# A change to a kernel

A Trainium2 kernel in Tile for eight cores. Each change is traced through the code before it is run; then its result is given, and at the end why.

## The inputs

From the reference program:

~~~python
kernel_name = 'mk_seq_postln_d1_jaxref_r4_5ff36b'
~~~

The reference program's inputs, by name, type and shape, before any split over the cores:

~~~text
L0_attn_x: bfloat16 [8, 512, 256]
L0_attn_W_disp: bfloat16 [256, 256]
L0_attn_W_val: bfloat16 [256, 256]
L0_attn_rel_pos_emb: bfloat16 [64, 16]
L0_attn_strain_fused_w: bfloat16 [32, 16]
L0_attn_strain_fused_b: bfloat16 [32]
L0_attn_pos_proj_w: bfloat16 [16, 16]
L0_attn_bond_out_w: bfloat16 [1, 16]
L0_attn_damage_out_w: bfloat16 [1, 16]
L0_attn_damage_out_b: bfloat16 [1]
L0_attn_c_proj_w: bfloat16 [256, 256]
L0_ffn_W1: bfloat16 [1024, 256]
L0_ffn_b1: bfloat16 [1024]
L0_ffn_W2: bfloat16 [256, 1024]
L0_ffn_b2: bfloat16 [256]
~~~

## The kernel

This version passes the check below.

~~~python
import concourse.bass as bass
from concourse import mybir
A = mybir.ActivationFunctionType
O = mybir.AluOpType
X = mybir.AxisListType.X
ENG = mybir.EngineType
F32 = mybir.dt.float32
BF = mybir.dt.bfloat16
T = 512
PAD = 64
TP = T + PAD
DG = 16
CHUNKS = [(0, 256, 4), (256, 128, 8), (384, 128, 8)]
EPS = 1e-5
T0 = 6.0
LAT = 0.13
RINGS = {"psu": 2, "lb": 1, "ld": 1, "misc": 2, "U": 3, "V": 2, "t_": 2, "L": 1, "E": 1, "H": 1, "WT": 1, "at": 2}
def input_shard_spec():
    return {"L0_attn_x": (("core_a", "core_b", "hbm"), None, None)}
def view(ap, off, dims):
    return bass.AP(ap.tensor, ap.offset + off, [list(ap.ap[0])] + [list(d) for d in dims])
class Node:
    def __init__(self, eng, cost, fn, deps, pri, after, alloc, use):
        self.eng, self.cost, self.fn, self.pri, self.after = eng, cost, fn, pri, after
        self.deps = [d for d in deps if d is not None]
        self.alloc = alloc
        self.users = {a: [self] for a in alloc}
        self.end = None
        for tag, owner in use:
            owner.users[tag].append(self)
            self.deps.append(owner)
class Plan:
    def __init__(self):
        self.nodes = []
        self.fill = self.last = None
    def add(self, eng, cost, fn, deps=(), pri=0.0, after=0.0, alloc=(), use=()):
        n = Node(eng, cost, fn, deps, pri, after, alloc, use)
        self.nodes.append(n)
        return n
    def emit(self, free):
        rings = {t: [] for t in RINGS}
        todo = {}
        for n in self.nodes:
            todo.setdefault(n.eng, []).append(n)
        left = len(self.nodes)
        while left:
            best = None
            for eng, ns in todo.items():
                cand = []
                for n in ns:
                    t = max(n.after, free[eng])
                    ok = True
                    for d in n.deps:
                        if d.end is None:
                            ok = False
                            break
                        t = max(t, d.end + (LAT if d.eng != eng else 0.06))
                    if not ok:
                        continue
                    for tag in n.alloc:
                        ring = rings[tag]
                        if len(ring) >= RINGS[tag]:
                            for u in ring[-RINGS[tag]].users[tag]:
                                if u.end is None:
                                    ok = False
                                    break
                                t = max(t, u.end + (LAT if u.eng != eng else 0))
                        if not ok:
                            break
                    if ok:
                        cand.append((t, n))
                if not cand:
                    continue
                t0 = min(c[0] for c in cand)
                t, n = min((c for c in cand if c[0] <= t0 + 0.15), key=lambda c: (c[1].pri, c[0]))
                if best is None or t < best[0]:
                    best = (t, n)
            t, n = best
            gap = t - free[n.eng]
            if n.eng == "PE" and gap > 0.3 and self.fill is not None and self.last.end is not None:
                self.fill(int(gap * 0.75 / 0.11))
            n.fn()
            n.end = t + n.cost
            free[n.eng] = n.end
            for tag in n.alloc:
                rings[tag].append(n)
            todo[n.eng].remove(n)
            left -= 1
        return max(free.values())
def kernel(tc, ins, outs):
    nc = tc.nc
    with (
        tc.sbuf_pool(name="const", bufs=1) as cp,
        tc.sbuf_pool(name="work", bufs=2) as wp,
        tc.psum_pool(name="pu", bufs=2) as pu,
        tc.psum_pool(name="pl", bufs=1) as pl,
        tc.psum_pool(name="pm", bufs=2) as pm,
        tc.manual_schedule(engines={ENG.PE, ENG.Activation, ENG.DVE, ENG.Pool}),
    ):
        body(tc, nc, ins, outs[0], cp, wp, pu, pl, pm)
def body(tc, nc, ins, out, cp, wp, pu, pl, pm):
    x_d = ins["L0_attn_x"]
    NC = len(CHUNKS)
    plan = Plan()
    PE, ACT, DVE, POOL, SP = "PE", "ACT", "DVE", "POOL", "SP"
    def misc(shape, dt, name):
        return pm.tile(shape, dt, name=name, tag="misc")
    warm = cp.tile([1, 2], F32, name="warm")
    nc.vector.memset(warm[:], 0.0)
    fill = cp.tile([128, 512], BF, name="fill")
    nc.vector.memset(fill[:], 0.0)
    xn = cp.tile([128, 4, 256], BF, name="xn")
    xr = x_d[0].rearrange("(a p) c -> p a c", p=128)
    wf = cp.tile([32, 16], BF, name="wf")
    wd = cp.tile([128, 2, 256], BF, name="wd")
    rel = cp.tile([64, 16], BF, name="rel")
    pw = cp.tile([16, 16], BF, name="pw")
    vec = cp.tile([128, 5], BF, name="vec")
    sb = ins["L0_attn_strain_fused_b"][:]
    db = ins["L0_attn_damage_out_b"][:]
    wb_ = ins["L0_attn_bond_out_w"][0]
    wd_ = ins["L0_attn_damage_out_w"][0]
    nc.scalar.dma_start(out=wd[:], in_=ins["L0_attn_W_disp"].rearrange("(g p) c -> p g c", p=128))
    nc.sync.dma_start(out=wf[:], in_=ins["L0_attn_strain_fused_w"][:, :])
    nc.sync.dma_start(out=xn[:, 0:2, :], in_=xr[:, 0:2, :])
    nc.scalar.activation(warm[:, 0:1], warm[:, 0:1], A.Gelu)
    for j in (1, 0):
        nc.sync.dma_start(out=vec[:, j : j + 1], in_=bass.AP(sb.tensor, sb.offset + 16 * j, [[0, 8], [1, 16], [1, 1]]))
    nc.sync.dma_start(out=rel[:], in_=ins["L0_attn_rel_pos_emb"][:, :])
    nc.sync.dma_start(out=pw[:], in_=ins["L0_attn_pos_proj_w"][:, :])
    for j, t in ((2, wb_), (3, wd_)):
        nc.sync.dma_start(out=vec[:, j : j + 1], in_=bass.AP(t.tensor, t.offset, [[0, 8], [1, 16], [1, 1]]))
    nc.sync.dma_start(out=vec[:, 4:5], in_=bass.AP(db.tensor, db.offset, [[0, 128], [1, 1]]))
    nc.sync.dma_start(out=xn[:, 2:4, :], in_=xr[:, 2:4, :])
    wv = cp.tile([128, 2, 256], BF, name="wv")
    nc.sync.dma_start(out=wv[:], in_=ins["L0_attn_W_val"].rearrange("(g p) c -> p g c", p=128))
    w1 = cp.tile([128, 8, 256], BF, name="w1")
    nc.sync.dma_start(out=w1[:], in_=ins["L0_ffn_W1"].rearrange("(a p) c -> p a c", p=128))
    w2 = cp.tile([128, 2, 1024], BF, name="w2")
    nc.sync.dma_start(out=w2[:], in_=ins["L0_ffn_W2"].rearrange("(a p) f -> p a f", p=128))
    cw = cp.tile([128, 2, 256], BF, name="cw")
    nc.sync.dma_start(out=cw[:], in_=ins["L0_attn_c_proj_w"].rearrange("(g p) c -> p g c", p=128))
    b1r = cp.tile([4, 2, 128], BF, name="b1r")
    nc.sync.dma_start(out=b1r[:], in_=ins["L0_ffn_b1"].rearrange("(b a c) -> a b c", a=4, b=2))
    b2r = cp.tile([1, 256], BF, name="b2r")
    nc.sync.dma_start(out=b2r[:], in_=ins["L0_ffn_b2"].rearrange("(a c) -> a c", a=1))
    ident = cp.tile([128, 128], BF, name="ident")
    nc.gpsimd.memset(ident[:], 1.0)
    hm = cp.tile([128, 8], BF, name="hm")
    nc.gpsimd.memset(hm[:], 1.0)
    nc.gpsimd.affine_select(ident[:], ident[:], [[-1, 128]], O.is_equal, 0.0, base=0, channel_multiplier=1)
    nc.gpsimd.affine_select(hm[:], hm[:], [[-16, 8]], O.is_ge, 0.0, base=0, channel_multiplier=1)
    nc.gpsimd.affine_select(hm[:], hm[:], [[16, 8]], O.is_ge, 0.0, base=15, channel_multiplier=-1)
    nident = cp.tile([128, 128], BF, name="nident")
    nc.gpsimd.memset(nident[:], -1.0)
    nc.gpsimd.affine_select(nident[:], nident[:], [[-1, 128]], O.is_equal, 0.0, base=0, channel_multiplier=1)
    xT = cp.tile([128, 2, TP], BF, name="xT")
    Pb = cp.tile([128, 2, TP], BF, name="Pb")
    Pd = cp.tile([128, 2, TP], BF, name="Pd")
    Pe = cp.tile([128, 2, T], BF, name="Pe")
    nc.vector.memset(Pb[:, :, 0:PAD], 0.0)
    nc.vector.memset(Pd[:, :, 0:PAD], 0.0)
    WO = cp.tile([128, 2, 4, 32], BF, name="WO")
    nc.vector.memset(WO[:], 0.0)
    onec = cp.tile([128, 1], BF, name="onec")
    nc.vector.memset(onec[:], 1.0)
    ones1 = cp.tile([1, 128], BF, name="ones1")
    nc.vector.memset(ones1[:], 1.0)
    ind4 = ident[0:4, 0:4]
    mhalf = cp.tile([128, 1], F32, name="mhalf")
    nc.vector.memset(mhalf[:], -0.5)
    onf = cp.tile([128, 128], F32, name="onf")
    nc.vector.memset(onf[:], 1.0)
    def filler(cnt, n=256):
        for _ in range(cnt):
            nc.tensor.matmul(idle[0][:, 0:n], fill[:, 0:128], fill[:, 0:n], start=True, stop=True)
    idle = [pl.tile([128, 512], F32, name="ld", tag="ld")]
    filler(6)
    wfr = cp.tile([32, 8, 16], BF, name="wfr")
    nc.vector.tensor_copy(wfr[:], view(wf[:], 0, [[0, 8], [1, 16]]))
    pf = misc([128, 32], F32, "pf")
    nc.tensor.matmul(pf[:], wfr[:].rearrange("p a b -> p (a b)"), ident[0:32, 0:32], start=True, stop=True)
    bd = cp.tile([128, 2, 8, 16], BF, name="bd")
    for ty in (1, 0):
        nc.vector.tensor_tensor(
            bd[:, ty], view(pf[:], ty * 16, [[0, 8], [1, 16]]), view(hm[:], 0, [[1, 8], [0, 16]]), O.mult
        )
    WcT = cp.tile([128, 2, 2, 2, 128], BF, name="WcT")
    def combine_pe(ty, ct):
        ps = misc([128, 2, 128], F32, "psw")
        for g in range(2):
            nc.tensor.matmul(
                ps[:, g], wd[:, g, ct * 128 : (ct + 1) * 128], bd[:, ty].rearrange("p b c -> p (b c)"),
                start=True, stop=True,
            )
        return ps
    def combine_out(ty, ct, ps, copy):
        copy(WcT[:, ty, ct], ps[:])
    vecf = cp.tile([128, 5], F32, name="vecf")
    def turn_x_pe(a0, ct):
        ps = misc([128, 256], BF, "psx")
        for a in range(2):
            nc.tensor.transpose(ps[:, a * 128 : (a + 1) * 128], xn[:, a0 + a, ct * 128 : (ct + 1) * 128], ident[:])
        return ps
    def turn_x_out(a0, ct, ps, copy):
        copy(xT[:, ct, PAD + a0 * 128 : PAD + a0 * 128 + 256], ps[:])
    def project_pe(a0, ty, g):
        c0 = PAD + a0 * 128
        ps = misc([128, 256], F32, "psp")
        for ct in range(2):
            nc.tensor.matmul(ps[:], WcT[:, ty, ct, g], xT[:, ct, c0 : c0 + 256], start=ct == 0, stop=ct == 1)
        return ps
    def project_out(a0, ty, g, ps, copy):
        c0 = PAD + a0 * 128
        copy((Pd if ty else Pb)[:, g, c0 : c0 + 256], ps[:])
    def project_bias(a0):
        c0 = PAD + a0 * 128
        nc.vector.tensor_scalar(
            Pe[:, :, a0 * 128 : a0 * 128 + 256], Pd[:, :, c0 : c0 + 256], vecf[:, 1:2], None, O.subtract
        )
    two = (nc.scalar.copy, nc.vector.tensor_copy)
    pss = [combine_pe(1, ct) for ct in range(2)]
    for ct in range(2):
        combine_out(1, ct, pss[ct], two[ct])
    pss = [turn_x_pe(0, ct) for ct in range(2)]
    for ct in range(2):
        turn_x_out(0, ct, pss[ct], two[1 - ct])
    nc.vector.tensor_copy(vecf[:, 1:2], vec[:, 1:2])
    pss = [project_pe(0, 1, g) for g in range(2)]
    for g in range(2):
        project_out(0, 1, g, pss[g], two[g])
    project_bias(0)
    idr = cp.tile([16, 8, 16], BF, name="idr")
    relT = cp.tile([16, 64], BF, name="relT")
    pwT = cp.tile([16, 128], BF, name="pwT")
    pos = cp.tile([128, 64], F32, name="pos")
    def rel_pe():
        ps = misc([16, 64], BF, "psr")
        nc.tensor.transpose(ps[:], rel[:], ident[0:64, 0:64])
        return ps
    def rel_out(ps):
        nc.vector.tensor_copy(relT[:], ps[:])
    def pw_pe():
        ps = misc([16, 128], F32, "psr2")
        nc.tensor.matmul(ps[:], pw[:], idr[:].rearrange("p a b -> p (a b)"), start=True, stop=True)
        return ps
    def pw_out(ps):
        nc.vector.tensor_copy(pwT[:], ps[:])
    def pos_pe():
        ps = misc([128, 64], F32, "psr3")
        nc.tensor.matmul(ps[:], pwT[:], relT[:], start=True, stop=True)
        return ps
    def pos_out(ps):
        nc.vector.tensor_copy(vecf[:, 0:1], vec[:, 0:1])
        nc.vector.tensor_scalar(pos[:], ps[:], vecf[:, 0:1], None, O.add)
    g0b = cp.tile([128, 1], F32, name="g0b")
    g0d = cp.tile([128, 1], F32, name="g0d")
    hbd = cp.tile([128, 1], F32, name="hbd")
    Gb = [cp.tile([128, DG, 2, 256], BF, name=f"Gb{i}") for i in range(2)]
    Gd = [cp.tile([128, DG, 2, 256], BF, name=f"Gd{i}") for i in range(2)]
    for i in range(2):
        for u in range(4):
            d0 = 16 * i + 4 * u
            if d0:
                for G in (Gb, Gd):
                    nc.gpsimd.memset(G[i][:, 4 * u : 4 * u + 4, :, 0:d0], 0.0)
    mW = cp.tile([2, 2, 16], BF, name="mW")
    nc.gpsimd.memset(mW[:], 0.0)
    nc.gpsimd.affine_select(mW[:], mW[:], [[-1, 2], [0, 16]], O.not_equal, 1.0, base=0, channel_multiplier=1)
    mR = wp.tile([2, 64, 32], BF, name="mR", tag="WT", bufs=1)
    Zs = {}
    for w in sorted({n // 8 for _, n, _ in CHUNKS}):
        Zs[w] = cp.tile([128, w * (w + 64)], BF, name=f"Z{w}")
    VP = [cp.tile([96, 8, 256], BF, name=f"VP{i}") for i in range(2)]
    vt = cp.tile([128, 4, 256], BF, name="vt")
    Sel = cp.tile([128, 8, 2, 128], BF, name="Sel")
    pmask = cp.tile([128, 2], F32, name="pmask")
    def edge_mask():
        nc.gpsimd.memset(mR[:], 0.0)
        nc.gpsimd.affine_select(mR[:], mR[:], [[-1, 64], [1, 32]], O.is_ge, -1e30, base=0, channel_multiplier=32)
    def clear_z(w):
        nc.gpsimd.memset(Zs[w][:], 0.0)
    def make_sel():
        nc.gpsimd.memset(VP[0][0:64, 0:2], 0.0)
        nc.gpsimd.memset(Sel[:], 1.0)
        nc.gpsimd.affine_select(
            Sel[:], Sel[:], [[-16, 8], [-8, 2], [-1, 8], [0, 16]], O.is_equal, 0.0, base=0, channel_multiplier=1
        )
    def small_vectors():
        nc.vector.tensor_copy(vecf[:, 2:5], vec[:, 2:5])
        nc.vector.tensor_scalar(hbd[:], vecf[:, 4:5], 0.5, None, O.mult)
        for ty in range(2):
            nc.vector.tensor_scalar(
                view(WO[:], ty * 128, [[40, 4], [1, 8]]), view(hm[:], 0, [[0, 4], [1, 8]]),
                vecf[:, 2 + ty : 3 + ty], None, O.mult,
            )
        nc.vector.tensor_reduce(pmask[:], view(hm[:], 0, [[1, 2], [2, 4]]), X, O.add)
    def pair(cost_pe, fpe, cost_dve, fdve, deps=(), pri=0.0, after=0.0):
        box = []
        a = plan.add(PE, cost_pe, lambda: box.append(fpe()), deps, pri, after, alloc=["misc"])
        return plan.add(DVE, cost_dve, lambda: fdve(box[0]), (), pri, use=[("misc", a)])
    n_idr = plan.add(DVE, 0.1, lambda: nc.vector.tensor_copy(idr[:], view(ident[0:16, :], 0, [[0, 8], [1, 16]])),
                     pri=0)
    n_comb = [
        pair(0.25, lambda ct=ct: combine_pe(0, ct), 0.33, lambda ps, ct=ct: combine_out(0, ct, ps, nc.vector.tensor_copy),
             pri=T0 - 4)
        for ct in range(2)
    ]
    n_rel = pair(0.2, rel_pe, 0.1, rel_out, pri=T0 - 3.8)
    n_pw = pair(0.2, pw_pe, 0.2, pw_out, [n_idr], T0 - 3.6)
    n_pos = [pair(0.2, pos_pe, 0.3, pos_out, [n_rel, n_pw], T0 - 3)]
    n_pos += [
        pair(0.45, lambda g=g: project_pe(0, 0, g), 0.33, lambda ps, g=g: project_out(0, 0, g, ps, nc.vector.tensor_copy),
             n_comb, T0 - 3.2)
        for g in range(2)
    ]
    n_small = plan.add(DVE, 0.6, small_vectors, pri=T0 + 6, after=6.0)
    n_mask = plan.add(POOL, 4.2, edge_mask, pri=T0 + 2)
    n_sel = plan.add(POOL, 5.0, make_sel, pri=T0 + 30)
    n_clear = {w: plan.add(POOL, 2.0, lambda w=w: clear_z(w), pri=T0 + 28) for w in Zs}
    xdone = [
        pair(0.25, lambda ct=ct: turn_x_pe(2, ct), 0.2,
             lambda ps, ct=ct: turn_x_out(2, ct, ps, nc.vector.tensor_copy), pri=T0 + 8, after=T0 + 2)
        for ct in range(2)
    ]
    pdone = [
        pair(0.3, lambda ty=ty, g=g: project_pe(2, ty, g), 0.33,
             lambda ps, ty=ty, g=g: project_out(2, ty, g, ps, nc.vector.tensor_copy), xdone, T0 + 18)
        for ty in range(2) for g in range(2)
    ]
    pdone.append(plan.add(DVE, 0.22, lambda: project_bias(2), pdone, T0 + 20))
    wvT = cp.tile([128, 2, 256], BF, name="wvT")
    cwT = cp.tile([128, 2, 2, 256], BF, name="cwT")
    def turn_w(src, ct):
        ps = misc([128, 256], BF, "pst")
        for g in range(2):
            nc.tensor.transpose(ps[:, g * 128 : (g + 1) * 128], src[:, g, ct * 128 : (ct + 1) * 128], ident[:])
        return ps
    def cw_out(ps, ct):
        for e in range(2):
            nc.vector.tensor_scalar(cwT[:, ct, e], ps[:], pmask[:, e : e + 1], None, O.mult)
    n_wv = [
        pair(0.25, lambda ct=ct: turn_w(wv, ct), 0.2, lambda ps, ct=ct: nc.vector.tensor_copy(wvT[:, ct], ps[:]),
             pri=T0 + 18, after=T0 + 4)
        for ct in range(2)
    ]
    n_cw = [
        pair(0.25, lambda ct=ct: turn_w(cw, ct), 0.7, lambda ps, ct=ct: cw_out(ps, ct), [n_small], T0 + 40, T0 + 6)
        for ct in range(2)
    ]
    def values_pe(a):
        ps = misc([128, 256], F32, "psv")
        for ct in range(2):
            nc.tensor.matmul(
                ps[:], xT[:, ct, PAD + a * 128 : PAD + a * 128 + 128], wvT[:, ct], start=ct == 0, stop=ct == 1
            )
        return ps
    n_val = [
        pair(0.3, lambda a=a: values_pe(a), 0.35, lambda ps, a=a: nc.vector.tensor_copy(vt[:, a], ps[:]),
             n_wv + (xdone if a >= 2 else []), T0 + 22)
        for a in range(4)
    ]
    def windows(ci):
        t0, n, _ = CHUNKS[ci]
        w = n // 8
        for c in range(8):
            base = t0 + c * w - 64
            s0 = max(0, base)
            while s0 < base + w + 64:
                s1 = min(base + w + 64, (s0 // 128 + 1) * 128)
                p0 = s0 % 128
                nc.sync.dma_start(out=VP[ci % 2][s0 - base : s1 - base, c], in_=vt[p0 : p0 + s1 - s0, s0 // 128])
                s0 = s1
    ab = cp.tile([128, 2], F32, name="ab")
    th = cp.tile([128, 2], F32, name="th")
    nth = cp.tile([128, 2], F32, name="nth")
    W1T = cp.tile([128, 2, 1024], BF, name="W1T")
    W2T = cp.tile([128, 8, 256], BF, name="W2T")
    def magnitude(j, i):
        w = (w1, w2)[j]
        nc.vector.tensor_reduce(
            ab4[:, j, i : i + 1], w[:].rearrange("p a c -> p (a c)")[:, i * 512 : (i + 1) * 512], X, O.add,
            apply_absolute_value=True,
        )
    ab4 = cp.tile([128, 2, 4], F32, name="ab4")
    def thresholds_pe():
        ps = misc([128, 2], F32, "psab")
        nc.tensor.matmul(ps[:], onf[:], ab[:], start=True, stop=True)
        return ps
    def thresholds_out(ps):
        nc.vector.tensor_scalar(th[:], ps[:], 1.0 / (1024 * 256), 1e-8, O.mult, O.max)
        nc.vector.tensor_scalar(th[:], th[:], 0.5, None, O.mult)
        nc.vector.tensor_scalar(nth[:], th[:], -1.0, None, O.mult)
    Q = {}
    def quantize(j, step):
        w = (w1, w2)[j][:].rearrange("p a c -> p (a c)")
        if step == 0:
            Q["a"] = wp.tile([128, 2048], BF, name="qa", tag="E", bufs=1)
            Q["b"] = wp.tile([128, 2048], BF, name="qb", tag="H", bufs=1)
            nc.vector.tensor_scalar(Q["a"][:], w, th[:, j : j + 1], None, O.is_gt)
        elif step == 1:
            nc.vector.tensor_scalar(Q["b"][:], w, nth[:, j : j + 1], None, O.is_lt)
        else:
            nc.vector.tensor_tensor(w, Q["a"][:], Q["b"][:], O.subtract)
    mags = [
        plan.add(DVE, 0.6, lambda j=j, i=i: magnitude(j, i), pri=T0 + 6 + 1.5 * (4 * j + i), after=T0 + 3 + 2 * j)
        for j in range(2) for i in range(4)
    ]
    n_ab = plan.add(DVE, 0.1, lambda: nc.vector.tensor_reduce(ab[:], ab4[:], X, O.add), mags, T0 + 18)
    n_th = pair(0.3, thresholds_pe, 0.4, thresholds_out, [n_ab], T0 + 18)
    n_q = []
    for j in range(2):
        q0 = plan.add(DVE, 0.75, lambda j=j: quantize(j, 0), [n_th] + n_q[-1:], T0 + 26, alloc=["E", "H"])
        q1 = plan.add(DVE, 0.75, lambda j=j: quantize(j, 1), [], T0 + 26, use=[("H", q0)])
        n_q.append(plan.add(DVE, 1.2, lambda j=j: quantize(j, 2), [q1], T0 + 26, use=[("E", q0), ("H", q0)]))
    def turn_w1(ct, f4):
        ps = misc([128, 512], BF, "pst")
        for f in range(4):
            nc.tensor.transpose(ps[:, f * 128 : (f + 1) * 128], w1[:, f4 * 4 + f, ct * 128 : (ct + 1) * 128], ident[:])
        return ps
    def turn_w2(f2):
        ps = misc([128, 2, 256], BF, "pst")
        for f in range(2):
            for dt_ in range(2):
                ft = f2 * 2 + f
                nc.tensor.transpose(ps[:, f, dt_ * 128 : (dt_ + 1) * 128], w2[:, dt_, ft * 128 : (ft + 1) * 128], ident[:])
        return ps
    n_w1 = [
        pair(0.5, lambda ct=ct, f4=f4: turn_w1(ct, f4), 0.35,
             lambda ps, ct=ct, f4=f4: nc.vector.tensor_copy(W1T[:, ct, f4 * 512 : (f4 + 1) * 512], ps[:]),
             [n_q[0]], T0 + 50)
        for ct in range(2) for f4 in range(2)
    ]
    n_w2 = [
        pair(0.5, lambda f2=f2: turn_w2(f2), 0.35,
             lambda ps, f2=f2: nc.vector.tensor_copy(W2T[:, f2 * 2 : f2 * 2 + 2], ps[:]), [n_q[1]], T0 + 60)
        for f2 in range(4)
    ]
    units = [(ci, j, u) for ci, (t0, n, du) in enumerate(CHUNKS) for j in range(64 // DG) for u in range(DG // du)]
    Us, Ls, PMs, S = {}, {}, {}, {}
    due = T0
    wait_g = {}
    seg_nodes = {}
    gelu_nodes = {}
    every = cp.tile([128, 8, 4, 256], BF, name="every")
    def add_unit(ci, j, u):
        nonlocal due
        t0, n, du = CHUNKS[ci]
        k0 = du * u
        d0 = j * DG + k0
        lo = max(0, d0 - t0)
        m = n - lo
        c0 = PAD + t0 + lo
        f = 1 if d0 == 0 else 0
        kd = 256 // n
        nv = du // (2 * kd)
        gb = Gb[j % 2][:, :, :, 0:n]
        gd = Gd[j % 2][:, :, :, 0:n]
        frac = m / n
        key = (ci, j, u)
        start = key == units[0]
        pdeps = pdone if t0 >= 256 else []
        bdeps = pdone if t0 >= 256 else n_pos[1:]
        gdeps = wait_g.get(j % 2, [])
        def bond_sub():
            U = Us[key] = wp.tile([128, du, 2, n], BF, name="U", bufs=3)
            nc.vector.tensor_tensor(
                U[:, f:, :, lo:n],
                view(Pb[:], c0 - d0 - f, [[-1, du - f], [TP, 2], [1, m]]),
                view(Pb[:], c0, [[0, du - f], [TP, 2], [1, m]]),
                O.subtract,
            )
        def bond_add():
            U = Us[key]
            for k in range(f, du):
                d = d0 + k
                nc.vector.tensor_scalar(U[:, k, :, lo:n], U[:, k, :, lo:n], pos[:, 63 - d : 64 - d], None, O.add)
        def bond_act():
            U = Us.pop(key)
            nc.scalar.activation(gb[:, k0 + f : k0 + du, :, lo:n], U[:, f:, :, lo:n], A.Gelu)
            if start:
                nc.scalar.activation(g0b[:], pos[:, 63:64], A.Gelu)
        b1 = plan.add(DVE, 0.07 + 1.07 * frac, bond_sub, bdeps, due - 4, alloc=["U"])
        b2 = plan.add(DVE, du * (0.06 + n * frac / 1930), bond_add, n_pos[:1], due - 4, use=[("U", b1)])
        deps = list(gdeps)
        mine = []
        box = {}
        def dmg_pe(v):
            ps = box[v] = pu.tile([128, 2, kd, 2, n], F32, name="psu")
            fv = f if v == 0 else 0
            for neg in range(2):
                for b in range(2):
                    d = d0 + (2 * v + b) * kd
                    fb = fv if b == 0 else 0
                    if fb == kd:
                        continue
                    rhs = (
                        view(Pe[:], c0 - PAD, [[0, kd - fb], [T, 2], [1, m]]) if neg
                        else view(Pd[:], c0 - d - fb, [[-1, kd - fb], [TP, 2], [1, m]])
                    )
                    nc.tensor.matmul(
                        ps[:, b, fb:, :, lo:n], (nident if neg else ident)[:], rhs, start=neg == 0, stop=neg == 1
                    )
        def dmg_act(v):
            ps = box.pop(v)
            fv = f if v == 0 else 0
            pv = ps[:].rearrange("p b k g t -> p (b k) g t")
            ka = k0 + 2 * v * kd
            nc.scalar.activation(gd[:, ka + fv : ka + 2 * kd, :, lo:n], pv[:, fv:, :, lo:n], A.Gelu)
            if start and v == 0:
                nc.scalar.activation(g0d[:], vecf[:, 1:2], A.Gelu)
        pooled = len(gelu_nodes) >= 2
        kv = nv * kd
        def pool_sub():
            V = box["V"] = wp.tile([128, kv, 2, n], BF, name="V")
            d = d0 + du - kv
            nc.gpsimd.tensor_tensor(
                V[:, :, :, lo:n],
                view(Pd[:], c0 - d, [[-1, kv], [TP, 2], [1, m]]),
                view(Pe[:], c0 - PAD, [[0, kv], [T, 2], [1, m]]),
                O.subtract,
            )
        def pool_act():
            nc.scalar.activation(gd[:, k0 + du - kv : k0 + du, :, lo:n], box.pop("V")[:, :, :, lo:n], A.Gelu)
        acts = []
        for v in range(nv // 2 if pooled else nv):
            p = plan.add(PE, 1.06 * frac, lambda v=v: dmg_pe(v), pdeps, due - 2 + 0.9 * v, alloc=["psu"])
            a = plan.add(ACT, 0.05 + 0.855 * frac, lambda v=v: dmg_act(v), deps, due + 0.9 * v - (1 if start else 0),
                         use=[("psu", p)])
            acts.append(a)
        if pooled:
            p = plan.add(POOL, 0.06 + 1.96 * frac, pool_sub, pdeps, due - 4, alloc=["V"])
            acts.append(plan.add(ACT, 0.09 + 0.855 * frac, pool_act, deps, due + 0.9, use=[("V", p)]))
        a = plan.add(ACT, 0.09 + 1.71 * frac, bond_act, deps + [b2], due + 1, use=[("U", b1)])
        acts.append(a)
        gz = S.get("g0")
        if f:
            for G, g0, d in ((gd, g0d, acts[0]), (gb, g0b, acts[-1])):
                acts.append(plan.add(
                    POOL, 0.6, lambda G=G, g0=g0: nc.gpsimd.tensor_copy(G[:, 0], view(g0[:], 0, [[0, 2], [0, n]])),
                    [d] if start else gdeps + [gz], due - 30,
                ))
        if start:
            S["g0"] = acts[nv]
        gelu_nodes[key] = acts
        due += 0.2 + 3.43 * frac
    acc = {}
    def add_contract(ci, j, lo, hi, si, deps):
        t0, n, du = CHUNKS[ci]
        w = n // 8
        nd = hi - lo
        gb = Gb[j % 2][:, :, :, 0:n]
        gd = Gd[j % 2][:, :, :, 0:n]
        edge = t0 == 0
        box = {}
        def con(ty):
            G = (gb, gd)[ty]
            dst = box[ty] = pl.tile([128, nd, w], F32, name=("lb", "ld")[ty], tag=("lb", "ld")[ty])
            masked = edge and ty == 0
            if masked:
                nc.tensor.matmul(
                    dst[0:32], mW[:].rearrange("p a b -> p (a b)"), mR[:, j * DG + lo : j * DG + hi, :],
                    start=True, stop=False, tile_position=(0, 0),
                )
            for k in range(4):
                for q in range(4):
                    e, g = k // 2, k % 2
                    c = 2 * q + e
                    nc.tensor.matmul(
                        dst[32 * q : 32 * q + 32], WO[:, ty, k], G[:, lo:hi, g, c * w : (c + 1) * w],
                        start=k == 0 and not (masked and q == 0), stop=k == 3, tile_position=(0, 32 * q),
                    )
        def tanh():
            box["t"] = wp.tile([128, nd, w], F32, name="t_", bufs=2)
            nc.scalar.activation(box["t"][:], box[1][:], A.Tanh, bias=hbd[:], scale=0.5)
        def stt():
            if si == 0:
                Ls[ci] = wp.tile([128, 64, w], F32, name="L", bufs=1)
                PMs[ci] = wp.tile([128, 5, w], F32, name="PM")
            L = Ls[ci][:, j * DG + lo : j * DG + hi, :]
            nc.vector.scalar_tensor_tensor(L, box["t"][:], -5.0, box[0][:], O.mult, O.add)
        def pmax():
            L = Ls[ci][:, j * DG + lo : j * DG + hi, :]
            nc.vector.tensor_reduce(PMs[ci][:, si], L.rearrange("p d i -> p i d"), X, O.max)
        cost = 0.27 * 4 * nd * w / 512
        deps = deps + [n_small] + S.get("con", [])
        c1 = plan.add(PE, cost, lambda: con(1), deps, due, alloc=["ld"])
        c0 = plan.add(PE, cost, lambda: con(0), deps + ([n_mask] if edge else []), due + 0.1, alloc=["lb"])
        S["con"] = [c1, c0]
        t = plan.add(ACT, 0.15 + nd * w / 1150, tanh, [], due - 8, alloc=["t_"], use=[("ld", c1)])
        if si == 0:
            s = plan.add(DVE, 0.07 + nd * w / 950, stt, [], due, alloc=["L"], use=[("lb", c0), ("t_", t)])
            S["L", ci] = s
        else:
            s = plan.add(DVE, 0.07 + nd * w / 950, stt, [], due, use=[("lb", c0), ("t_", t), ("L", S["L", ci])])
        m = plan.add(DVE, 0.07 + nd * w / 950, pmax, [s], due, use=[("L", S["L", ci])])
        seg_nodes.setdefault(ci, []).append(m)
        return [c1, c0]
    def open_collective(ci):
        t0, n, _ = CHUNKS[ci]
        a0, nt = t0 // 128, n // 128
        dst = every[:, :, a0 : a0 + nt, :].rearrange("p r a c -> p r (a c)")
        ctx = tc.collective(replica_groups=[list(range(8))], shared_outs=[dst], sems=1)
        S["cc"] = (ctx, ctx.__enter__(), dst)
    def add_norm(src, dst, pe, base, deps=()):
        box = {}
        def stats():
            stt = wp.tile([128, 6], F32, name="stt", bufs=4)
            nc.vector.bn_stats(stt[:], src())
            mv = box["mv"] = wp.tile([128, 2], F32, name="mv", bufs=4)
            nc.vector.bn_aggr(mv[:], stt[:])
            va = box["va"] = wp.tile([128, 1], F32, name="va", bufs=4)
            nc.vector.tensor_scalar(va[:], mv[:, 1:2], EPS, None, O.add)
        def root():
            rs = box["rs"] = wp.tile([128, 1], F32, name="rs", bufs=4)
            nc.gpsimd.tensor_tensor(rs[:], box["va"][:], mhalf[:], O.pow)
        def apply():
            nc.vector.tensor_scalar(dst(), src(), box["mv"][:, 0:1], box["rs"][:], O.subtract, O.mult)
        s = plan.add(DVE, 0.73, stats, deps, base, use=[("misc", pe)])
        r = plan.add(POOL, 0.52, root, [s], base)
        return plan.add(DVE, 0.45, apply, [r], base, use=[("misc", pe)])
    prev_pv = {}
    def add_attend(ci):
        t0, n, _ = CHUNKS[ci]
        w = n // 8
        nt = n // 128
        ctile = 128 // w
        kk = w + 64
        last = ci == NC - 1
        base = due - 20
        Z, vp = Zs[w], VP[ci % 2]
        Zv = Z[:].rearrange("p (i s) -> p i s", s=kk)
        B = {}
        halves = 2 if last else 1
        hw = w // halves
        def peak():
            B["mx"] = wp.tile([128, w], F32, name="mx")
            ns = len(seg_nodes[ci])
            nc.vector.tensor_reduce(B["mx"][:], PMs[ci][:, 0:ns].rearrange("p j i -> p i j"), X, O.max)
        def shift(h):
            if h == 0:
                B["E"] = wp.tile([128, 64, w], BF, name="E", bufs=1)
            sl = slice(h * hw, (h + 1) * hw)
            (nc.vector if last else nc.gpsimd).tensor_tensor(
                B["E"][:, :, sl], Ls[ci][:, :, sl], view(B["mx"][:], h * hw, [[0, 64], [1, hw]]), O.subtract
            )
        def expo(h):
            nc.scalar.activation(
                view(Z[:], 64 + h * hw * (kk + 1), [[-1, 64], [kk + 1, hw]]), B["E"][:, :, h * hw : (h + 1) * hw], A.Exp
            )
            if h == halves - 1:
                nc.scalar.activation(warm[:, 0:1], warm[:, 1:2], A.Gelu)
        pk = plan.add(DVE, 0.15, peak, seg_nodes[ci], base)
        eng, rate = (DVE, 930) if last else (POOL, 510)
        sh, ex = [], []
        for h in range(halves):
            if h == 0:
                s = plan.add(eng, 0.1 + 64 * hw / rate, lambda: shift(0), [pk], base, alloc=["E"], use=[("L", S["L", ci])])
            else:
                s = plan.add(eng, 0.1 + 64 * hw / rate, lambda h=h: shift(h), [pk, sh[0]], base, use=[("E", sh[0]), ("L", S["L", ci])])
            sh.append(s)
        for h in range(halves):
            deps = [sh[h], n_clear[w]]
            ex.append(plan.add(
                ACT, 0.1 + 64 * hw / 1150 + (1.4 if h == 0 else 0) + (1.4 if h == halves - 1 else 0),
                lambda h=h: expo(h), deps, base, use=[("E", sh[0])],
            ))
        wt_owner = None
        turned = []
        def turn_pe(b):
            if b == 0:
                B["WT"] = wp.tile([kk, w, 128], BF, name="WT", bufs=1)
            ps = B["tp", b] = misc([128, 8, 128], BF, "psz")
            for i in range(8):
                nc.tensor.transpose(ps[0:kk, i], Zv[:, b * 8 + i], ident[:])
        def turn_out(b):
            nc.vector.tensor_copy(B["WT"][:, b * 8 : b * 8 + 8], B.pop(("tp", b))[0:kk])
        for b in range(w // 8):
            e = ex[b * 8 // hw]
            if b == 0:
                p = wt_owner = plan.add(PE, 0.55, lambda: turn_pe(0), [e, n_mask], base, alloc=["WT", "misc"])
            else:
                p = plan.add(PE, 0.55, lambda b=b: turn_pe(b), [e], base, alloc=["misc"], use=[("WT", wt_owner)])
            turned.append(plan.add(DVE, 0.62, lambda b=b: turn_out(b), [], base, use=[("misc", p), ("WT", wt_owner)]))
        def sums():
            B["SM"] = misc([128, w], F32, "SM")
            for i in range(w):
                nc.tensor.matmul(B["SM"][:, i : i + 1], B["WT"][:, i], onec[0:kk], start=True, stop=True)
        def recip():
            B["rc"] = wp.tile([128, w], BF, name="rc")
            with nc.allow_low_precision(reason="row scale, multiplied into a bf16 product"):
                nc.vector.reciprocal(B["rc"][:], B.pop("SM")[:])
        sm = plan.add(PE, 0.03 * w, sums, turned, base + 0.1, alloc=["misc"], use=[("WT", wt_owner)])
        rc = plan.add(DVE, 0.17, recip, [], base, use=[("misc", sm)])
        proj_done = []
        x1s = B["x1"] = []
        norm1 = []
        x1t_done = []
        def weigh(tt, ft):
            AT = B["AT", tt, ft] = misc([128, 2, 128], F32, "AT")
            for cl in range(ctile):
                c = tt * ctile + cl
                for q in range(4):
                    hp = ft * 4 + q
                    nc.tensor.matmul(
                        AT[32 * q : 32 * q + 32, :, cl * w : (cl + 1) * w], vp[0:kk, c, hp * 32 : hp * 32 + 32],
                        view(B["WT"][:], c * 16 + 2 * hp, [[1, 2], [128, w]]),
                        start=True, stop=True, tile_position=(0, 32 * q),
                    )
        def spread(tt):
            RT = B["RT", tt] = misc([128, 2, 128], F32, "RT")
            for ft in range(2):
                for cl in range(ctile):
                    nc.tensor.matmul(
                        RT[:, ft, cl * w : (cl + 1) * w], Sel[:, tt * ctile + cl, ft], B["rc"][:], start=True, stop=True
                    )
        def spread_out(tt):
            rr = B["rr", tt] = wp.tile([128, 2, 128], F32, name="rr")
            (nc.scalar.copy if last else nc.vector.tensor_copy)(rr[:], B.pop(("RT", tt))[:])
        def scale(tt, ft):
            if ft == 0:
                B["at", tt] = wp.tile([128, 2, 2, 128], BF, name="at")
            nc.vector.tensor_tensor(
                B["at", tt][:, ft], B.pop(("AT", tt, ft))[:], view(B["rr", tt][:], 128 * ft, [[0, 2], [1, 128]]), O.mult
            )
        def proj_x(tt):
            ps = B["psy", tt] = misc([128, 256], F32, "psy")
            nc.tensor.matmul(ps[:], ident[:], xn[:, t0 // 128 + tt], start=True, stop=False)
        def proj(tt):
            at = B["at", tt]
            for ft in range(2):
                for e in range(2):
                    nc.tensor.matmul(
                        B["psy", tt][:], at[:, ft, e], cwT[:, ft, e], start=False, stop=ft == 1 and e == 1
                    )
        def x1_tile(tt):
            if tt == 0:
                B["x1"] = wp.tile([128, nt, 256], BF, name="x1")
                B["x1T"] = wp.tile([128, 2, n], BF, name="x1T")
            return B["x1"][:, tt]
        def x1_turn(tt):
            ps = B["pt", tt] = misc([128, 256], BF, "psx1")
            for ct in range(2):
                nc.tensor.transpose(ps[:, ct * 128 : (ct + 1) * 128], B["x1"][:, tt, ct * 128 : (ct + 1) * 128], ident[:])
        def x1_turn_out(tt):
            nc.vector.tensor_copy(
                B["x1T"][:, :, tt * 128 : (tt + 1) * 128], B.pop(("pt", tt))[:].rearrange("p (a b) -> p a b", a=2)
            )
        win = S["win", ci]
        pvs = []
        sc_prev = prev_pv.get("scale", [])
        for tt in range(nt):
            b = base + tt * 0.5
            rt = plan.add(PE, 0.03 * 2 * ctile + 0.1, lambda tt=tt: spread(tt), [rc, n_sel], b, alloc=["misc"])
            ro = plan.add(ACT if last else DVE, 0.33, lambda tt=tt: spread_out(tt), [], b, use=[("misc", rt)])
            av = plan.add(PE, 0.03 * 4 * ctile, lambda tt=tt: weigh(tt, 0), [win, ro] + turned + sc_prev, b,
                          alloc=["misc"], use=[("WT", wt_owner)])
            sc = plan.add(DVE, 0.34, lambda tt=tt: scale(tt, 0), [ro], b, alloc=["at"], use=[("misc", av)])
            av1 = plan.add(PE, 0.03 * 4 * ctile, lambda tt=tt: weigh(tt, 1), [av], b, alloc=["misc"],
                           use=[("WT", wt_owner)])
            sc1 = plan.add(DVE, 0.34, lambda tt=tt: scale(tt, 1), [ro], b, use=[("at", sc), ("misc", av1)])
            sc_prev = [sc1]
            pvs += [av, av1]
            px = plan.add(PE, 0.15, lambda tt=tt: proj_x(tt), [av1 if last else sc1], b, alloc=["misc"])
            py = px
            pj = plan.add(PE, 0.6, lambda tt=tt: proj(tt), n_cw, b, use=[("at", sc), ("at", sc), ("misc", px)])
            pj.deps.append(sc1)
            norm1.append(pj)
            nrm = add_norm(lambda tt=tt: B["psy", tt][:], lambda tt=tt: x1_tile(tt), py, b, norm1[-2:])
            norm1.append(nrm)
            xt = plan.add(PE, 0.25, lambda tt=tt: x1_turn(tt), [nrm], b, alloc=["misc"])
            x1t_done.append(plan.add(DVE, 0.2, lambda tt=tt: x1_turn_out(tt), [], b, use=[("misc", xt)]))
        prev_pv["scale"] = sc_prev
        prev_pv[ci] = pvs
        nf = 4
        def ffn1_bias(f0):
            ps = B["ph", f0] = pu.tile([128, nf, n], F32, name="psh", tag="psu")
            if f0 == 0:
                B["H"] = wp.tile([128, 8, n], BF, name="H", bufs=1)
            fb = 512 // n
            for f in range(0, nf, fb):
                nc.tensor.matmul(
                    ps[:, f : f + fb], b1r[:, f0 // 4], view(ind4, f, [[1, fb], [0, n]]), start=True, stop=False
                )
        def ffn1(f0):
            ps = B["ph", f0]
            for f in range(nf):
                fs = slice((f0 + f) * 128, (f0 + f + 1) * 128)
                for ct in range(2):
                    nc.tensor.matmul(
                        ps[:, f], W1T[:, ct, fs], B["x1T"][:, ct], start=False, stop=ct == 1 and (f + 1) * n % 512 == 0
                    )
        def ffn1_act(f0):
            nc.scalar.activation(B["H"][:, f0 : f0 + nf], B.pop(("ph", f0))[:], A.Gelu)
        def ffn2_bias(tt):
            ps = B["pso", tt] = misc([128, 256], F32, "pso")
            nc.tensor.matmul(ps[:], ones1[:, 0:128], b2r[:], start=True, stop=False)
            nc.tensor.matmul(ps[:], ident[:], B["x1"][:, tt], start=False, stop=False)
        def ffn2(tt):
            for f in range(8):
                nc.tensor.matmul(
                    B["pso", tt][:], B["H"][:, f, tt * 128 : (tt + 1) * 128], W2T[:, f], start=False, stop=f == 7
                )
        def y_tile(tt):
            if tt == 0:
                B["y"] = wp.tile([128, nt, 256], BF, name="y")
            return B["y"][:, tt]
        hs = []
        h_owner = None
        for f0 in range(0, 8, nf):
            b = base + 2 + 0.1 * f0
            pc = 1.2 if n == 256 else 0.9
            early = [turned[-1]] if last else x1t_done + n_w1
            if f0 == 0:
                p = h_owner = plan.add(PE, pc / 2, lambda: ffn1_bias(0), early, b, alloc=["psu", "H"])
            else:
                p = plan.add(PE, pc / 2, lambda f0=f0: ffn1_bias(f0), early, b, alloc=["psu"], use=[("H", h_owner)])
            q = plan.add(PE, pc, lambda f0=f0: ffn1(f0), x1t_done + n_w1, b, use=[("psu", p)])
            hs.append(plan.add(ACT, 0.06 + nf * n / 1180, lambda f0=f0: ffn1_act(f0), [q], base,
                               use=[("psu", p), ("H", h_owner)]))
        ys = []
        for tt in range(nt):
            b = base + 3 + tt * 0.5
            p = plan.add(PE, 0.25, lambda tt=tt: ffn2_bias(tt), x1t_done if last else hs + n_w2, b, alloc=["misc"])
            q = plan.add(PE, 1.0, lambda tt=tt: ffn2(tt), hs + n_w2, b, use=[("misc", p), ("H", h_owner)])
            ys.append(q)
            ys.append(add_norm(lambda tt=tt: B["pso", tt][:], lambda tt=tt: y_tile(tt), p, b, ys[-2:]))
        def send():
            ctx, cc, dst = S.pop("cc")
            recv = cc.sems[0]
            inc = cc.remote_dma_broadcast_einops(
                dst, B["y"][:].rearrange("p a c -> p (a c)"), remote_sem=recv, repeat="R p f -> S p R f"
            )
            cc.wait_inc(recv, inc, acquire=[dst])
            ctx.__exit__(None, None, None)
            if not last:
                open_collective(ci + 1)
            for tt in range(nt):
                a = t0 // 128 + tt
                nc.sync.dma_start(
                    out=out[:, a * 128 : a * 128 + 128, :].rearrange("r p c -> p r c"), in_=every[:, :, a, :]
                )
        plan.add(POOL, 0.5, send, ys + prev_pv.get("send", []), base + 5)
        prev_pv["send"] = [plan.nodes[-1]]
    open_collective(0)
    for ci, (t0, n, du) in enumerate(CHUNKS):
        last = ci == NC - 1
        deps = n_val + prev_pv.get(ci - 2, [])
        if ci == 0:
            deps = deps + [n_sel]
        S["win", ci] = plan.add(SP, 8.0, lambda ci=ci: windows(ci), deps, due)
        si = 0
        for j in range(64 // DG):
            cons = []
            nu = DG // du
            for u in range(nu):
                add_unit(ci, j, u)
                fine = last and j == 3
                if fine or u == nu - 1:
                    us = [u] if fine else range(nu)
                    lo = du * u if fine else 0
                    deps = [a for uu in us for a in gelu_nodes[ci, j, uu]]
                    cons += add_contract(ci, j, lo, du * (u + 1), si, deps)
                    si += 1
            wait_g[j % 2] = cons
        add_attend(ci)
    def keep_warm(cnt):
        if not S.get("idle"):
            S["idle"] = True
            idle[0] = pl.tile([128, 512], F32, name="ld", tag="ld")
        filler(cnt)
    plan.fill, plan.last = keep_warm, S["con"][0]
    plan.emit({PE: T0 - 1.5, ACT: T0 - 0.2, DVE: T0 - 0.3, POOL: T0 - 2, SP: T0})
~~~

## The check

Each version is built for the chip and then run in the instruction-level simulator with its race detector on. The run must end, and the outputs must be finite and agree with the reference within bounds. A version can fail by a data race, a semaphore race, a deadlock, NaN or inf, wrong values, a read of memory that it has not written, or a refusal by the build. The simulator fills memory that was never written with NaN and refuses most reads of bytes that still belong to an earlier tile. Tile gives a tile its slot at its first write; tiles of one tag take their slots in the order in which the code first writes them, while other ready work may be reordered; a deadlock over slots is found when the kernel is built.

## Change 1, to the kernel above

~~~diff
--- before.py
+++ after.py
@@ -314,6 +314,9 @@
              n_comb, T0 - 3.2)
         for g in range(2)
     ]
+    posr = cp.tile([128, 64, 32], BF, name="posr")
+    n_posr = plan.add(POOL, 2.0, lambda: nc.gpsimd.tensor_copy(posr[:], view(pos[:], 63, [[-1, 64], [0, 32]])),
+                      n_pos[:1], T0 + 35)
     n_small = plan.add(DVE, 0.6, small_vectors, pri=T0 + 6, after=6.0)
     n_mask = plan.add(POOL, 4.2, edge_mask, pri=T0 + 2)
     n_sel = plan.add(POOL, 5.0, make_sel, pri=T0 + 30)
@@ -472,6 +475,10 @@
             )
         def bond_add():
             U = Us[key]
+            if n == 128:
+                uv = view(U[:], 0, [[2 * n, du], [32, 2 * n // 32], [1, 32]])
+                nc.vector.tensor_tensor(uv, uv, view(posr[:], 32 * d0, [[32, du], [0, 2 * n // 32], [1, 32]]), O.add)
+                return
             for k in range(f, du):
                 d = d0 + k
                 nc.vector.tensor_scalar(U[:, k, :, lo:n], U[:, k, :, lo:n], pos[:, 63 - d : 64 - d], None, O.add)
@@ -481,7 +488,7 @@
             if start:
                 nc.scalar.activation(g0b[:], pos[:, 63:64], A.Gelu)
         b1 = plan.add(DVE, 0.07 + 1.07 * frac, bond_sub, bdeps, due - 4, alloc=["U"])
-        b2 = plan.add(DVE, du * (0.06 + n * frac / 1930), bond_add, n_pos[:1], due - 4, use=[("U", b1)])
+        b2 = plan.add(DVE, 1.14 if n == 128 else du * (0.13 + 2 * n * frac / 3840), bond_add, n_pos[:1] if n == 256 else [n_posr], due - 4, use=[("U", b1)])
         deps = list(gdeps)
         mine = []
         box = {}
~~~

### Trace

1. The hunks in order.
   - Hunk 1 adds const tile `posr` [128, 64, 32] BF and Pool node `n_posr`, which copies `pos` reversed and broadcast into it.
   - Hunk 2 gives `bond_add` a branch for `n == 128`: one DVE `tensor_tensor` add, in place over tag `U` through a hand-built view, with `posr` as second operand.
   - Hunk 3 alters the cost of `b2`, and its dependency to `n_posr` when n is 128. No PSUM bank, ring count or explicit semaphore changes.

2. Does `posr` fit? It adds 64*32*2 = 4096 bytes per partition.
   - Const before the change: the G tiles are 65536, `every` 16384, Z 8704, VP 8192, and the rest 47840 with small tiles rounded to 32 bytes, giving 146656.
   - Work: WT 8192, U 12288, V 4096, t_ 4096, L 8192, PM 1280, E and H 8192, norm scalars 512, mx and rc 384, rr and at 4096, x1, x1T and y 6144, giving 57472.
   - The sum is 204128, and 208224 with `posr`. The Trainium skill's SBUF page gives about 208 KiB usable. The visible tiles fit by about 4,600 bytes; any storage inside the collective is not printed.

3. Is the `posr` content right? `view(pos[:], 63, [[-1, 64], [0, 32]])` gives posr[d, r] = pos[63 - d]: d=0 reads column 63, d=31 column 32, d=63 column 0. The old loop used `pos[:, 63 - d : 64 - d]`, the same column. Both Pool operands are SBUF, and the fp32 to bf16 conversion is only a small rounding of an additive term. Indices close.

4. Is `posr` written before it is read? `n_posr` depends on `n_pos[:1]`, whose DVE function `pos_out` writes `pos`. `b2` depends on `[n_posr]` for n = 128, so `emit` calls the copy before the add. Tile then sees a write of `posr` followed by a read and supplies the cross-engine wait. `n_posr` is Pool work without a ring allocation, and `emit` places an allocation only after the users of the slot's earlier holder, so it likely adds no slot cycle. This closes.

5. Are the new views legal? For n = 128, du = 8, `U` is [128, 8, 2, 128], with row stride 256. `[[256, 8], [32, 8], [1, 32]]` covers offsets 0 through 7*256 + 7*32 + 31 = 2047, exactly the tile's 2048 elements. The posr view starts at 32*d0 and has steps 32, 0, 1; at d0 = 56 it ends at 2047, also in bounds. Both inputs start at partition 0, so no quadrant difference arises. Output equals first input element for element. Legal.

6. The old loop started at `f` and touched `lo:n`; the new view has neither limit. Are the dropped columns safe? Here t0 is 256 or 384 and d0 at most 56, so `lo = max(0, d0 - t0)` is 0 and m = 128. The columns close.

7. Is the dropped row safe? `f = 1 if d0 == 0 else 0` depends on d0 alone, so it is 1 for units (1, 0, 0) and (2, 0, 0).
   - For (1, 0, 0), `bond_sub` allocates a fresh `U` and writes `U[:, f:, :, lo:n]`, meaning rows 1 to 7: elements 256 to 2047.
   - No other node writes row 0 of that tile. `bond_act` reads `U[:, f:, ...]`, and row 0 of gb comes from `g0b` on Pool.
   - The new add reads `uv` from offset 0 and so reads elements 0 to 255, 512 bytes per partition, never written under this tile.

8. What do those bytes hold? Chunk 0 has 4*4 = 16 units, numbered 0 to 15, so (1, 0, 0) is the 17th `U` of a ring of 3. In rotation it takes the slot of units 1, 4, 7, 10 and 13. Unit 13 has d0 = 52 and wrote row 0 from column 52; earlier units wrote some columns to its left. The bytes therefore belong to earlier tiles, with a few perhaps never written. Whichever slot is taken, row 0 lacks a write by the current tile.

9. For a middle unit, (1, 1, 0) with d0 = 16, f is 0 and `bond_sub` writes all eight rows. The last unit, (2, 3, 1) with d0 = 56, is likewise complete. Only the d0 = 0 units are faulty.

10. Could the stale row spoil an output? Its sum stays in row 0 of U, which `bond_act` skips, so wrong output values would not follow. The read itself remains, on every schedule, and the check refuses most reads of bytes still owned by an earlier tile.

11. Ranking: the build-side questions of space, shape and ordering close on the printed lines. The certain fault is the DVE add of unit (1, 0, 0), reading U row 0 that `U[:, f:, :, lo:n]` left unwritten. The forecast is a refused read of unwritten or stale tile data, at the first n = 128 unit.

Verdict before the run: it reads memory that it has not written, or goes out of bounds (chance of passing: 4 in 100).

### Result

The version read memory that it had not written, or went out of bounds.

~~~text
concourse.bass_interp.WorkerFailure: Worker process crashed during simulation: 1 (exit code 1), 2 (exit code 1), 3 (exit code 1), 4 (exit code 1), 5 (exit code 1), 6 (exit code 1), 7 (exit code 1), 8 (exit code 1)
Worker 1 raised RuntimeError: Attempt to read data for sbuf tensor U_833 (id: 108) accessed memory that's potentially conflicting with
- U_350 (line 469, id: 69)
- U_402 (line 469, id: 73)
- U_520 (line 469, 
~~~

## Trying a fix

Steps 7 and 8 already found this fault. The message, cut after three owners, names sbuf tensor U_833 refused against the earlier tiles U_350, U_402 and U_520: the unwritten row 0 of a unit with d0 = 0, read by the new `bond_add` view. The add has to start at row `f`, as `bond_sub` and `bond_act` do.

~~~diff
--- before.py
+++ after.py
@@ -477,6 +477,8 @@
             U = Us[key]
             if n == 128:
-                uv = view(U[:], 0, [[2 * n, du], [32, 2 * n // 32], [1, 32]])
-                nc.vector.tensor_tensor(uv, uv, view(posr[:], 32 * d0, [[32, du], [0, 2 * n // 32], [1, 32]]), O.add)
+                uv = view(U[:], 2 * n * f, [[2 * n, du - f], [32, 2 * n // 32], [1, 32]])
+                nc.vector.tensor_tensor(
+                    uv, uv, view(posr[:], 32 * (d0 + f), [[32, du - f], [0, 2 * n // 32], [1, 32]]), O.add
+                )
                 return
             for k in range(f, du):
~~~

With f = 1 the view starts at element 256, covers seven rows and ends at 2047, exactly what `bond_sub` wrote; `posr` starts at row d0 + 1. With f = 0 nothing changes. No tile, node or dependency is added. The remaining risks are the rounding of `posr` to bf16 against the bounds, and a fault later in the run that the crash hid; the build has already accepted the space and the order. Chance of passing: 91 in 100.

The patched version passed the check.

The run confirms that the fused add passes once it starts at row `f`, with the bf16 `posr` within the bounds; the patched version was not run on a chip. The patch cures the fault: the unwritten row is no longer touched. It gives up no part of the change and adds no order. The same lines mend both units with d0 = 0 of the n = 128 chunks, and the 256-column chunk keeps the loop from `f`.

## Why change 1 failed

The rule comes from the stated check: most reads of bytes that still belong to an earlier tile are refused, this DVE add's included, even where no consumer uses the result. Before the change `for k in range(f, du)` kept the add to the rows that `bond_sub` had written.

By the code the chip's numbers should not have suffered: the sum landed in row 0 of `U`, `bond_act` reads `U[:, f:, ...]`, and row 0 of gb comes from `g0b`. This was not run on a chip.

The trace in hindsight. Step 7 decided it, setting the add's start at offset 0 against `U[:, f:, :, lo:n]`; the message then confirmed a conflict with older tiles of the same tag.

Recounted and holding: the sum 146656 + 57472 = 204128, with `posr` 208224, leaving about 4,600 of about 212,800; 7*256 + 7*32 + 31 = 2047; 16 chunk-0 units, with d0 = 52 for unit 13.

Step 8's rotation through units 1, 4, 7, 10 and 13 rested on a slot assignment that is not printed, and its conclusion did not depend on it. Step 2 left the collective's storage open; since the failing version reached simulation, the build accepted the space. Step 3's claim that the bf16 rounding of `posr` is small enough was borne out by the patched version's pass. Step 10's reading, that output values would survive, was not tested by a run. The trace named no second fault, and the patched version showed none.

To carry over. When a per-row loop that starts at `f` is fused into one instruction over a whole tile, compare the elements that the new view reads with those that the tile's producer writes, in every unit and first where `f` is 1, even if the consumer ignores that row.
